# First-sweep row scaling moved from the Vector engine to the Scalar engine, with its semaphores split into three

A Trainium2 kernel in raw Bass, reviewed for correctness before it was run.

## The reference

~~~python
import numpy as np
import jax
import jax.numpy as jnp
def _softmax(x, axis=-1):
    return jax.nn.softmax(x, axis=axis)
def _gelu(x):
    return jax.nn.gelu(x, approximate=True)
def _silu(x):
    return jax.nn.silu(x)
def _sigmoid(x):
    return jax.nn.sigmoid(x)
def _layernorm(x, axis=-1, eps=1e-5):
    m = jnp.mean(x, axis=axis, keepdims=True)
    v = jnp.var(x, axis=axis, keepdims=True)
    return (x - m) / jnp.sqrt(v + eps)
def _scatter_add(tgt, idx, src, axis=0):
    return tgt.at[idx].add(src)
def _segment_sum(src, seg, n):
    return jax.ops.segment_sum(src, seg, n)
kernel_name = 'mk_adj_preln_d2_adj_256_b3ee7e'
def setup_inputs(seed: int = 0):
    np.random.seed(seed)
    _w = jnp.asarray
    def _rec_inputs():
        import jax
        import jax.numpy as jnp
        _gk = jax.random.key(seed)
        x = -0.0005146 + 1 * jax.random.normal(jax.random.fold_in(_gk, 1), (8, 2048, 256), jnp.float32)
        _a = jax.random.bernoulli(jax.random.fold_in(_gk, 2), 0.015625, (8, 2048, 2048))
        _a = jnp.logical_or(_a, jnp.swapaxes(_a, -1, -2))
        _a = jnp.logical_or(_a, jnp.eye(2048, dtype=bool))
        adj = _a.astype(jnp.int32)
        return x, adj
    x, adj = _rec_inputs()
    def _L0_gnn_setup():
        import jax, jax.numpy as jnp
        import numpy as np
        B, N, C, OUT, S = (4, 2048, 256, 256, 25)
        DENSITY = 0.008
        key = jax.random.key(seed)
        kA, kX, kW = jax.random.split(key, 3)
        A = jax.random.bernoulli(kA, DENSITY, (B, N, N)).astype(jnp.int32)
        X = jax.random.normal(kX, (B, N, C), dtype=jnp.float32)
        W = jax.random.normal(kW, (2 * C, OUT), dtype=jnp.float32) * np.float32(1.0 / np.sqrt(2 * C))
        b = jnp.zeros((OUT,), dtype=jnp.float32)
        return {'A': A, 'X': X, 'W': W, 'b': b}
    _L0_gnn_all = _L0_gnn_setup()
    _L0_gnn_in = {k: v for k, v in _L0_gnn_all.items() if k in ('W', 'b', )}
    del _L0_gnn_all
    def _L1_gnn_setup():
        import jax, jax.numpy as jnp
        import numpy as np
        B, N, F_IN, F_OUT = (8, 2048, 256, 256)
        key = jax.random.key(seed)
        k1, k2, k3, k4 = jax.random.split(key, 4)
        inp = jax.random.normal(k1, (B, N, F_IN), dtype=jnp.float32)
        adj = jax.random.randint(k2, (B, N, N), 0, 2, dtype=jnp.int32)
        W = jax.random.normal(k3, (F_IN, F_OUT), dtype=jnp.float32) * (1.414 * (6.0 / (F_IN + F_OUT)) ** 0.5)
        a = jax.random.normal(k4, (2 * F_OUT, 1), dtype=jnp.float32) * (1.414 * (6.0 / (2 * F_OUT + 1)) ** 0.5)
        return {'inp': inp, 'adj': adj, 'W': W, 'a': a}
    _L1_gnn_all = _L1_gnn_setup()
    _L1_gnn_in = {k: v for k, v in _L1_gnn_all.items() if k in ('W', 'a', )}
    del _L1_gnn_all
    return {
        "x": x,
        "adj": adj,
        "L0_gnn_W": _L0_gnn_in["W"],
        "L0_gnn_b": _L0_gnn_in["b"],
        "L1_gnn_W": _L1_gnn_in["W"],
        "L1_gnn_a": _L1_gnn_in["a"],
    }
def reference(x, adj, L0_gnn_W, L0_gnn_b, L1_gnn_W, L1_gnn_a):
    import jax
    import jax.numpy as jnp
    def _L0_gnn_ref(A, X, W, b):
        import jax, jax.numpy as jnp
        import numpy as np
        B, N, C, OUT, S = (4, 2048, 256, 256, 25)
        DENSITY = 0.008
        mask = A != 0
        neg_inf = jnp.float32(-jnp.inf)
        pri = -jnp.arange(N, dtype=jnp.float32)
        scores = jnp.where(mask, pri, neg_inf)
        vals, idx = jax.lax.top_k(scores, S)
        valid = vals > neg_inf
        feats = jax.vmap(lambda x, i: x[i])(X, idx)
        feats = jnp.where(valid[..., None], feats, neg_inf)
        agg = feats.max(axis=2)
        degree = mask.sum(axis=-1)
        agg = jnp.where((degree <= S)[..., None], jnp.maximum(agg, 0.0), agg)
        h = jnp.concatenate([X, agg], axis=-1)
        out = jax.nn.relu(jnp.einsum('bnf,fo->bno', h, W) + b)
        return out
    def _L1_gnn_ref(inp, adj, W, a):
        import jax, jax.numpy as jnp
        import numpy as np
        B, N, F_IN, F_OUT = (8, 2048, 256, 256)
        h = jnp.einsum('bnf,fo->bno', inp, W)
        a1 = a[:F_OUT, 0]
        a2 = a[F_OUT:, 0]
        s1 = h @ a1
        s2 = h @ a2
        e = jax.nn.leaky_relu(s1[:, :, None] + s2[:, None, :], negative_slope=0.4)
        att = jnp.where(adj > 0, e, jnp.float32(-1e+20))
        att = jax.nn.softmax(att, axis=1)
        h_prime = jnp.einsum('bij,bjo->bio', att, h)
        return jax.nn.gelu(h_prime, approximate=False)
    h = jnp.maximum(_layernorm(x, axis=-1), 0.0)
    x = x + _L0_gnn_ref(adj, h, L0_gnn_W, L0_gnn_b)
    h = jnp.maximum(_layernorm(x, axis=-1), 0.0)
    x = x + _L1_gnn_ref(h, adj, L1_gnn_W, L1_gnn_a)
    return x
_drawn_inputs = setup_inputs
def setup_inputs(seed=0):
    import zlib
    import numpy as np
    out = dict(_drawn_inputs(seed))
    spreads = {'L0_gnn_b': (0.0, 0.1)}
    factors = {}
    for name, (base, spread) in spreads.items():
        noise = np.random.default_rng([zlib.crc32(name.encode()), seed]).standard_normal(out[name].shape)
        drawn = base * np.exp(spread * noise) if base else spread * noise
        out[name] = jnp.asarray(drawn.astype(out[name].dtype))
    for name, factor in factors.items():
        out[name] = (out[name] * factor).astype(out[name].dtype)
    return out
~~~

## The kernel before

This version passed the check below.

Parts that the change does not touch are left out, as marked.

~~~python
from contextlib import ExitStack
import concourse.bass as bass
from concourse import mybir
fp32 = mybir.dt.float32
bf16 = mybir.dt.bfloat16
i32 = mybir.dt.int32
u8 = mybir.dt.uint8
ALU = mybir.AluOpType
ACT = mybir.ActivationFunctionType
AX = mybir.AxisListType
P = 128
NB, N, C = 8, 2048, 256
TILES = N // P
HALF = N // 2
KEEP = 25
ROWS = N + 1
WORD = 8
WORDS = N // WORD
CHUNKS = (13, 12)
PAIRS = TILES // 2
N_FIRST = 6
EPS = 1e-5
EXP_AND_LN = 6
SLOPE = 0.4
BLOCKED = 1e30
PIECE = 512
C_ID, C_IOTA = 0, P
C_PACK = C_IOTA + WORD
C_ONE = C_PACK + 16
C_KEY = C_ONE + P
C_COLS = C_KEY + WORDS
class Order:
    def __init__(self, sem):
        self.sem, self.n = sem, 0
    def mark(self, instruction):
        instruction.then_inc(self.sem, 1)
        self.n += 1
        return self.n
def graph_layers(nc, x, adj, W0, b0, W1, a1, const_f, const_i, out):
    ctx = ExitStack()
    with ctx:
        def sb(name, shape, dt):
            return ctx.enter_context(nc.sbuf_tensor(name, shape, dt))
        def ps(name, shape, dt):
            return ctx.enter_context(nc.psum_tensor(name, shape, dt))
        def sem(name):
            return ctx.enter_context(nc.semaphore(name))
        table = [nc.dram_tensor(f"h_table{u}", (ROWS, C), fp32).ap() for u in range(2)]
        edges_t = nc.dram_tensor("edges_t", (NB * N, N), u8).ap()
        p_rest = nc.dram_tensor("p_rest", (TILES, P, HALF), fp32).ap()
        x1_dram = nc.dram_tensor("x1_rows", (NB * N, C), fp32).ap()
# ... lines 52 to 97 left out
        s1_acc = sb("s1_acc", [P, N], fp32)
        h_all = sb("h_all", [P, TILES, C + 1], fp32)
        s1_all = sb("s1_all", [P, N], fp32)
        s2p = sb("s2p", [P, TILES], fp32)
        s2n = sb("s2n", [P, TILES], fp32)
        edge = [sb(f"edge{u}", [P, 2, N], u8) for u in range(2)]
        nbt = sb("nbt", [P, N], bf16)
        val = [sb(f"val{u}", [P, N], fp32) for u in range(2)]
        lk = [sb(f"lk{u}", [P, N], fp32) for u in range(2)]
        hz = [sb(f"hz{u}", [P, C], fp32) for u in range(2)]
        m_t = sb("m_t", [P, 2], fp32)
        m_p = sb("m_p", [P, 2, N // PIECE], fp32)
        m_a = sb("m_a", [P, 2, 2], fp32)
        nb = sb("nb", [P, TILES], fp32)
        za = sb("za", [P, TILES], fp32)
        rz = sb("rz", [P, TILES], fp32)
        xo = sb("xo", [P, 8, C], fp32)
        go = sb("go", [P, 8, C], fp32)
        ps_av = ps("ps_av", [P, 8 * C], fp32)
        ps_n = ps("ps_n", [P, 1024], fp32)
        ps_c = ps("ps_c", [P, 512], fp32)
        ps_l = ps("ps_l", [P, 512], fp32)
        ps_t = ps_l
        sgt = ps_c[:, :].bitcast(bf16)
        words, keyed = ps_c[:, 0:WORDS], ps_c[:, WORDS:2 * WORDS]
        S = {n: sem(n) for n in (
            "consts_in", "weights_in", "bf16_ready", "weights_ready", "ones_ready", "zeros_ready", "zrow_stored",
            "signed", "signs_transposed", "bits_ready", "edges_ready", "edges_stored", "words_done", "words_scaled", "words_read",
            "idx_ready", "stats_ready", "ln_ready", "rs0_ready", "norm_ready", "hn_ready",
            "agg_ready", "cat_transposed", "cat_ready", "out0_done", "y1_ready", "y1_transposed", "h1t_ready",
            "h_done", "h_saved", "h_copied", "s_copied",
            "blocked_ready", "val_ready", "relu_ready", "relu_read", "leaky_ready", "exp_ready", "hz_ready", "av_done",
            "sweep_done", "gelu_done", "xo_in", "res_ready", "out_stored", "order")}
        adj_in = [sem(f"adj_in{u}") for u in range(2)]
        xo_last_in = sem("xo_last_in")
        p_stored = [sem(f"p_stored{u}") for u in range(2)]
        p_in = [sem(f"p_in{u}") for u in range(2)]
        first_in = [sem(f"first_in{m}") for m in range(PAIRS)]
        xn_in = [sem(f"xn_in{u}") for u in range(2)]
        hn_stored = [sem(f"hn_stored{u}") for u in range(2)]
        l_in = [sem(f"l_in{u}") for u in range(2)]
        x1_stored = [sem(f"x1_stored{u}") for u in range(2)]
        edge_in = [sem(f"edge_in{u}") for u in range(2)]
        gathered = [sem(f"gathered{c}") for c in range(len(CHUNKS))]
        maxed = [sem(f"maxed{c}") for c in range(len(CHUNKS))]
        def blocked_of(jj, drain):
            return gb[0][:, 8:12, :].rearrange("p k c -> p (k c)").bitcast(bf16) if drain and jj else nbt
        def lk_of(jj, u, drain):
            return gb[jj][:, 0:8, :].rearrange("p k c -> p (k c)") if drain and u == 0 else lk[jj]
        bn6_first = go[:, 0, 0:6 * TILES].rearrange("p (t s) -> p t s", s=6)
        mv_first = go[:, 1, 0:2 * TILES].rearrange("p (t s) -> p t s", s=2)
        lt_first = go[:, 2, 0:2 * TILES].rearrange("p (s t) -> p s t", s=2)
        ln_first, rs0_first, rs_first, nmr_first = [go[:, 3 + n, 0:TILES] for n in range(4)]
        def firsts(i):
            return i // 32 * 16 + min(i % 32, 16)
        def seconds(i):
            return i // 32 * 16 + max(i % 32 - 16, 0)
        xo_last = ad[0][:, :].bitcast(fp32).rearrange("p (k c) -> p k c", c=C)
        go_last = ad[1][:, :].bitcast(fp32).rearrange("p (k c) -> p k c", c=C)
        def first_rows(m):
            return h_all[:, 2 * m:2 * m + 2, 0:C]
        block = ctx.enter_context(nc.Block())
        @block.sync
        def _(sp):
            def load_adj(a, u):
                sp.dma_start(ad[u][:, :], adj_rows[bass.ds(a * P, P), :]).then_inc(adj_in[u], 16)
            def load_xn(m, dst, loaded):
                sp.dma_start(dst, x_rows[bass.ds(m * 2 * P, 2 * P), :].rearrange("(k p) c -> p k c", p=P)
                             ).then_inc(loaded, 16)
            def store_hn(tb, k, m, u, src):
# ... lines 168 to 170 left out
            def load_l(tb, b, t, u):
                sp.dma_start(xl[u][:, :], x_rows[bass.ds(b * N + t * P, P), :]).then_inc(l_in[u], 16)
                sp.dma_start(hl[u][:, 0, :], table[tb][t * P:(t + 1) * P, :]).then_inc(l_in[u], 16)
            def load_edge(bt_, t, u):
                sp.dma_start(edge[u][:, :, :], edges_t[bass.ds(bt_ * N + (t % 8) * 2 * P, 2 * P), :]
                             .rearrange("(k p) n -> p k n", p=P)).then_inc(edge_in[u], 16)
            sp.dma_start(cf[:, :], const_f[:, 0:C_PACK]).then_inc(S["consts_in"], 16)
# ... lines 178 to 199 left out
            def store_edges(b, q):
# ... lines 201 to 203 left out
                at = 4 * P * (q % 2)
                sp.dma_start(edges_t.rearrange("(b m p) n -> b p m n", p=P, m=TILES)[bass.ds(b, 1)]
                             .rearrange("b p m n -> p (b m) n")[:, :, q * 4 * P:(q + 1) * 4 * P],
                             stage[:, :, at:at + 4 * P]).then_inc(S["edges_stored"], 16)
            store_edges(0, 0)
            def store_p(i, jj):
                sp.wait_ge(S["exp_ready"], firsts(i) + 1)
                sp.wait_ge(p_in[jj], seconds(i) // 2 * 16)
                sp.dma_start(p_rest[i % 32], lk[jj][:, HALF:N]).then_inc(p_stored[jj], 16)
            def load_p(i, jj):
                sp.wait_ge(p_stored[jj], (seconds(i) // 2 + 1) * 16)
                sp.wait_ge(S["av_done"], i)
                sp.dma_start(lk[jj][:, 0:HALF], p_rest[i % 32 - 16]).then_inc(p_in[jj], 16)
            def step(b, tb, t, n, a, l, e, w, last, new, old):
# ... lines 218 to 227 left out
                if e:
# ... lines 229 to 232 left out
                    if w:
                        sp.wait_ge(S["blocked_ready"], (b - 1) * 16 + min(2 * t, 16))
                    load_edge(eb, nt, nt % 2)
                if l and not (b == NB - 1 and t == 15):
                    sp.wait_ge(S["cat_transposed"], v)
                    sp.wait_ge(S["stats_ready"], PAIRS + v)
                    if t == 15:
                        for k in range(2):
                            sp.wait_ge(hn_stored[k], b * 64 + 128)
                        load_l(1 - tb, b + 1, 0, 0)
                    else:
                        load_l(tb, b, t + 1, (t + 1) % 2)
                if old and not before and l:
# ... lines 246 to 251 left out
                if l:
                    sp.wait_ge(S["stats_ready"], PAIRS + v + 1)
                    sp.dma_start(x1_dram[bass.ds(v * P, P), :], x1[u][:, :]).then_inc(x1_stored[u], 16)
                if old and not before and l:
                    store_p(it - 1, 1)
# ... lines 257 to 263 left out
            def load_xo(bt_, h, f):
                sp.wait_ge(S["res_ready"], f)
                for u in range(2):
                    sp.wait_ge(x1_stored[u], bt_ * 128 + 128)
                sp.dma_start(xo[:, :, :], x1_dram[bass.ds(bt_ * N + h * HALF, HALF), :]
                             .rearrange("(k p) c -> p k c", p=P)).then_inc(S["xo_in"], 16)
            def store_out(bt_, h, f):
                sp.wait_ge(S["res_ready"], f + 1)
                sp.dma_start(out_rows[bass.ds(bt_ * N + h * HALF, HALF), :].rearrange("(k p) c -> p k c", p=P),
                             go[:, :, :]).then_inc(S["out_stored"], 16)
            def round_(b, tb, first=False, last=False, drain=False):
                for t in range(TILES // 2 if drain else TILES):
                    step(b, tb, t, n=0 <= t - N_FIRST < PAIRS and not last and not drain, a=not drain and not (last and t >= 10),
                         l=not drain, e=t == 15 or (not first and t < 7),
# ... lines 278 to 304 left out
        def _(pool):
            nc.gpsimd.memset(zeros[:, :], 0.0).then_inc(S["zeros_ready"], 1)
            pool.wait_ge(S["zrow_stored"], 32)
            for b in range(NB):
# ... lines 309 to 311 left out
                for t in range(TILES):
                    g, u, k = b * TILES + t, t % 2, 0
                    pool.wait_ge(S["idx_ready"], g + 1)
                    for c, n in enumerate(CHUNKS):
                        pool.wait_ge(maxed[c], g + 1)
                        for s in range(n):
                            pool.indirect_dma_start(gb[c][:, s + (c > 0), :], None, table[tb],
                                                    bass.IndirectOffsetOnAxis(idx[u][:, k:k + 1], 0)
                                                    ).then_inc(gathered[c], 16)
                            k += 1
        @block.scalar
        def _(act):
# ... lines 324 to 372 left out
            first_norms()
            for a in range(1, 4):
                first_masks(a)
            def blocked(i, k, jj, u, drain):
                act.wait_ge(edge_in[u], k * 16 + 16)
                act.wait_ge(S["val_ready"], firsts(i) - drain)
                nc.scalar.activation(blocked_of(jj, drain)[:, :], edge[u][:, jj, :], ACT.Identity, scale=BLOCKED, bias=-BLOCKED
                                     ).then_inc(S["blocked_ready"], 1)
            def relu_part(i, j, jj, u, drain):
                act.wait_ge(S["val_ready"], firsts(i) + 1)
                if i < (NB - 1) * 32:
                    relu_half(i, j, jj, 0)
                    return
                act.wait_ge(S["av_done"], i - 2 if drain else i)
                act.wait_ge(p_stored[jj], (NB - 1) * PAIRS * 16)
                nc.scalar.activation(lk_of(jj, u, drain)[:, :], val[jj][:, :], ACT.Relu, scale=1 - SLOPE,
                                     bias=s2p[:, bass.ds(j, 1)]).then_inc(S["relu_ready"], 1)
            def relu_half(i, j, jj, half):
                for p in range(half * HALF, half * HALF + HALF, PIECE):
                    k = firsts(i) * (N // PIECE) + p // PIECE
                    if k >= 2 and k % 4 == 1:
                        act.wait_ge(S["leaky_ready"], k // 4)
                    elif k >= 2:
                        act.wait_ge(S["relu_read"], (k - 2) // 4 * 3 + (k - 2) % 4 + 1)
                    nc.scalar.activation(ps_n[:, k % 2 * PIECE:(k % 2 + 1) * PIECE], val[jj][:, p:p + PIECE], ACT.Relu,
                                         scale=1 - SLOPE, bias=s2p[:, bass.ds(j, 1)]).then_inc(S["relu_ready"], 1)
            def exp_part(i, j, jj, u, drain):
                act.wait_ge(S["leaky_ready"], firsts(i) + 1)
                bias, q = nb[:, bass.ds(j, 1)], lk_of(jj, u, drain)
                nc.scalar.activation(q[:, :], q[:, :], ACT.Exp, bias=bias, accum_out=za[:, bass.ds(j, 1)]
                                     ).then_inc(S["exp_ready"], 1)
            def flush(f):
                act.wait_ge(S["sweep_done"], f + 1)
                act.wait_ge(S["out_stored"], f * 16)
                nc.scalar.activation(go[:, :, :], ps_av[:, :].rearrange("p (k c) -> p k c", c=C), ACT.Gelu
                                     ).then_inc(S["gelu_done"], 1)
                load_tables()
            def flush_last():
                act.wait_ge(S["sweep_done"], 2 * NB)
                for k0, k1, accumulators in ((0, 4, ps_n), (4, 6, ps_c), (6, 8, ps_l)):
                    ins = nc.scalar.activation(go_last[:, k0:k1, :], accumulators[:, :].rearrange("p (k c) -> p k c", c=C),
                                               ACT.Gelu)
                ins.then_inc(S["gelu_done"], 1)
            def step(b, i, u, t, n, a, l, new, old, fl, drain):
                v = b * TILES + i * 2 + u
                k = b * PAIRS + i
                it = (b - 1) * 32 + i * 4 + u * 2
                sweep, before = t // 8 % 2, (t - 1) // 8 % 2
                j = i * 4 + u * 2 - 16 * sweep
                j1 = j - 1 if t % 8 else 15
                j2 = j - 2 if t % 8 else 14
                start, rest = new and not sweep, old and not before
                if start:
                    blocked(it, (b - 1) * 4 + i, 0, u, drain and t > 0)
                if rest and not drain:
                    exp_part(it - 2, j2, 0, 1 - u, drain)
                if rest:
                    relu_part(it - 1, j1, 1, 1 - u, drain and t > 0)
                if rest and drain:
                    exp_part(it - 2, j2, 0, 1 - u, drain)
                if l:
                    act.wait_ge(S["cat_transposed"], v + 1)
                    nc.scalar.copy(hcat[:, :, :], ps_t[:, :].rearrange("p (k n) -> p k n", n=P)).then_inc(S["cat_ready"], 1)
                if rest and it - 1 < (NB - 1) * 32:
                    relu_half(it - 1, j1, 1, 1)
                if fl is not None:
                    flush(fl)
                if start:
                    blocked(it + 1, (b - 1) * 4 + i, 1, u, drain)
                if a:
                    sign(k + 2, v + 4, u)
                if l:
                    root(PAIRS + v, u, slice(0 if n else 2, 3))
                if a:
                    evacuate_signs(v + 4, (v + 4) % 8 * P, 0)
                if l:
                    act.wait_ge(S["norm_ready"], PAIRS + v + 1)
                    nc.scalar.activation(y1[:, :], x1[u][:, :], ACT.Relu, bias=nmr[u][:, 2:3], scale=rs[u][:, 2:3]
                                         ).then_inc(S["y1_ready"], 1)
                if a:
                    evacuate_signs(v + 4, (v + 4) % 8 * P, 1)
                if rest and not (drain and new):
                    exp_part(it - 1, j1, 1, 1 - u, drain)
                if l:
                    act.wait_ge(S["y1_transposed"], v + 1)
                    nc.scalar.copy(h1t[:, :, :], ps_t[:, 0:C].rearrange("p (k n) -> p k n", n=P)
                                   ).then_inc(S["h1t_ready"], 1)
                if start:
                    if not t:
                        act.wait_ge(S["s_copied"], b)
                    relu_part(it, j, 0, u, drain)
                if rest and drain and new:
                    exp_part(it - 1, j1, 1, 1 - u, drain)
                if t == 0 and new:
                    act.wait_ge(S["h_saved"], b * TILES)
                    act.wait_ge(S["hz_ready"], (b - 1) * 32)
                    nc.scalar.copy(h_all[:, :, :], h_acc[:, :, :]).then_inc(S["h_copied"], 1)
                if l:
                    act.wait_ge(S["h_done"], v + 1)
                    if not (b == 0):
                        act.wait_ge(S["s_copied"], b)
                        act.wait_ge(S["h_copied"], b)
                    nc.scalar.copy(h_acc[:, bass.ds(i * 2 + u, 1), :].rearrange("p a c -> p (a c)"), ps_l[:, 0:C + 1])
                    nc.scalar.copy(s1_acc[:, bass.ds((i * 2 + u) * P, P)], ps_l[:, 384:384 + P]).then_inc(S["h_saved"], 1)
                if a:
                    scale_words(v + 4)
                if n:
                    norm_pair(PAIRS + v, u, xn[u])
                if start and not drain:
                    relu_half(it, j, 0, 1)
            def round_(b, first=False, last=False, drain=False):
                def pair(i, t0):
                    for u in range(2):
                        t = t0 + u
                        one = b == 1
                        fl = {1: b * 2 - 3, 9: b * 2 - 2}.get(t) if not first and not (one and t == 1) else None
                        step(b, i, u, t, n=0 <= t - N_FIRST < PAIRS and not last and not drain, a=not drain and not (last and t >= 12),
                             l=not drain, new=not first, old=not first and not (one and t == 0), fl=fl, drain=drain)
                for i in range(PAIRS // 2 if drain else PAIRS):
                    pair(i, 2 * i)
            round_(0, first=True)
            round_(1)
            for b in range(2, NB - 1):
                round_(b)
            round_(NB - 1, last=True)
            round_(NB, drain=True)
            step(NB, PAIRS // 2, 0, PAIRS, n=False, a=False, l=False, new=False, old=True, fl=None, drain=True)
            flush(2 * NB - 2)
            flush_last()
        @block.vector
        def _(dve):
            order = S["order"]
            V = nc.vector
            def end_order(o):
                dve.wait_ge(order, o.n)
                dve.sem_clear(order)
            def first_statistics(o):
                for m in range(PAIRS):
                    dve.wait_ge(first_in[m], 16)
                    for k in range(2):
# ... lines 513 to 549 left out
            def search(o, a, u, find_words, find_nodes):
# ... lines 551 to 573 left out
                for r in range(1, 4):
# ... lines 575 to 577 left out
                    if find_nodes:
                        dve.wait_ge(order, nn)
                        nn = o.mark(V.match_replace(work, top2[:, 8 * r - 8:8 * r], nodes if r == 1 else work, 0.0))
                    if find_words and r < 3:
                        dve.wait_ge(order, nw)
# ... lines 583 to 598 left out
            def chunk_max(o, c, g, u=0):
                dve.wait_ge(gathered[c], (g + 1) * (16 * CHUNKS[c]))
                if c > 0:
                    dve.wait_ge(maxed[c - 1], g + 2)
                dst = gb[1][:, 0, :] if c == 0 else hl[u][:, 1, :]
                if c:
                    dve.wait_ge(S["cat_transposed"], g)
# ... lines 606 to 636 left out
            def item_value(o, i, j, jj, drain):
                off = blocked_of(jj, drain)
                if not (i < 2):
                    dve.wait_ge(S["leaky_ready"], firsts(i) - 1)
                dve.wait_ge(S["blocked_ready"], firsts(i) + 1)
                dve.wait_ge(order, o.n)
                for p in range(0, N, PIECE):
                    q = p // PIECE
                    ins = V.tensor_tensor_reduce(out=val[jj][:, p:p + PIECE], in0=off[:, p:p + PIECE],
                                                 in1=s1_all[:, p:p + PIECE], scale=1.0, scalar=-3e38,
                                                 op0=ALU.add, op1=ALU.max, accum_out=m_p[:, jj, q:q + 1])
                ins.then_inc(S["val_ready"], 1)
            def item_bounds(o, i, j):
                dve.wait_ge(S["val_ready"], firsts(i) + 2)
                dve.wait_ge(order, o.n)
                n = o.mark(V.tensor_reduce(m_t[:, :], m_p[:, :, :], AX.X, ALU.max))
                dve.wait_ge(order, n)
                o.mark(V.tensor_scalar(m_a[:, 1, :], m_t[:, :], -SLOPE, None, ALU.mult))
                n = o.mark(V.scalar_tensor_tensor(out=m_a[:, 0, :], in0=m_t[:, :], scalar=SLOPE - 1,
                                                  in1=s2n[:, bass.ds(j, 2)], op0=ALU.mult, op1=ALU.add))
                dve.wait_ge(order, n)
                o.mark(V.scalar_tensor_tensor(out=nb[:, bass.ds(j, 2)], in0=m_a[:, 0, :], scalar=0.0,
                                              in1=m_a[:, 1, :], op0=ALU.min, op1=ALU.add))
            def item_leaky(o, i, jj, u, drain):
                q = lk_of(jj, u, drain)
                if i >= (NB - 1) * 32:
                    dve.wait_ge(S["relu_ready"], (NB - 1) * TILES * (N // PIECE) + firsts(i) - (NB - 1) * TILES + 1)
                    for p in range(0, N, PIECE):
                        ins = V.scalar_tensor_tensor(out=q[:, p:p + PIECE], in0=val[jj][:, p:p + PIECE], scalar=SLOPE,
                                                     in1=q[:, p:p + PIECE], op0=ALU.mult, op1=ALU.add)
                    ins.then_inc(S["leaky_ready"], 1)
                    return
                dve.wait_ge(S["av_done"], i)
                dve.wait_ge(p_stored[jj], firsts(i) // 2 * 16)
                for p in range(0, N, PIECE):
                    k = firsts(i) * (N // PIECE) + p // PIECE
                    dve.wait_ge(S["relu_ready"], k + 1)
                    ins = V.scalar_tensor_tensor(out=q[:, p:p + PIECE], in0=val[jj][:, p:p + PIECE], scalar=SLOPE,
                                                 in1=ps_n[:, k % 2 * PIECE:(k % 2 + 1) * PIECE], op0=ALU.mult, op1=ALU.add)
                    ins.then_inc(S["relu_read"] if p + PIECE < N else S["leaky_ready"], 1)
            def item_rows(o, i, j, jj, sweep):
                if sweep == 0:
                    dve.wait_ge(S["exp_ready"], firsts(i) + 1)
                    n = o.mark(V.reciprocal(rz[:, bass.ds(j, 1)], za[:, bass.ds(j, 1)]))
                    dve.wait_ge(order, n)
                dve.wait_ge(S["av_done"], i)
                V.tensor_scalar(hz[jj][:, :], h_all[:, bass.ds(j, 1), 0:C].rearrange("p a c -> p (a c)"),
                                rz[:, bass.ds(j, 1)], None, ALU.mult).then_inc(S["hz_ready"], 1)
            def flush(o, f):
                dve.wait_ge(S["gelu_done"], f + 1)
                dve.wait_ge(S["xo_in"], f * 16 + 16)
                dve.wait_ge(order, o.n)
                for k in range(0, 8, PIECE // C):
                    ins = V.tensor_tensor(go[:, k:k + PIECE // C, :], go[:, k:k + PIECE // C, :],
                                          xo[:, k:k + PIECE // C, :], ALU.add)
                ins.then_inc(S["res_ready"], 1)
            def flush_last(o):
                dve.wait_ge(S["gelu_done"], 2 * NB)
                dve.wait_ge(xo_last_in, 16)
                dve.wait_ge(order, o.n)
                V.tensor_tensor(go_last, go_last, xo_last, ALU.add).then_inc(S["res_ready"], 1)
            def take_s1(o, b):
                dve.wait_ge(S["h_saved"], b * TILES)
                if not (b == 1):
                    dve.wait_ge(S["val_ready"], (b - 1) * 16)
                o.mark(V.tensor_copy(s1_all[:, :], s1_acc[:, :]))
            def take_s2(o, b):
                o.mark(V.tensor_scalar(s2p[:, :], h_acc[:, :, C], 1 - SLOPE, None, ALU.mult))
                V.tensor_scalar(s2n[:, :], h_acc[:, :, C], SLOPE - 1, None, ALU.mult).then_inc(S["s_copied"], 1)
            def step(o, b, i, u, t, n, words, nodes, l, g, new, old, fl, drain):
                v = b * TILES + i * 2 + u
                it = (b - 1) * 32 + i * 4 + u * 2
                sweep, before = t // 8 % 2, (t - 1) // 8 % 2
                j = i * 4 + u * 2 - 16 * sweep
                j1 = j - 1 if t % 8 else 15
                j2 = j - 2 if t % 8 else 14
                if l:
                    chunk_max(o, 1, v, u)
# ... lines 715 to 721 left out
                if old:
                    if t == 1:
                        dve.wait_ge(S["h_copied"], b)
                    item_rows(o, it - 2, j2, 0, before)
                    if not t:
                        item_rows(o, it - 1, j1, 1, before)
                if old and not drain and not before:
                    item_leaky(o, it - 1, 1, 1 - u, drain)
# ... lines 730 to 755 left out
                if l:
                    normaliser(o, PAIRS + v, u, slice(0 if n else 2, 3))
                if g:
                    chunk_max(o, 0, v + 1)
# ... lines 760 to 769 left out
                if old and t:
                    item_rows(o, it - 1, j1, 1, before)
                if new and not drain and not sweep:
                    item_leaky(o, it, 0, u, drain)
            def round_(b, first=False, last=False, drain=False):
                def pair(i, t0):
                    o = Order(order)
                    for u in range(2):
                        t = t0 + u
                        one = b == 1
                        fl = {1: b * 2 - 3, 9: b * 2 - 2}.get(t) if not first and not (one and t == 1) else None
                        step(o, b, i, u, t, n=0 <= t - N_FIRST < PAIRS and not last and not drain,
                             words=not drain and not (last and t >= 13), nodes=not drain and not (last and t >= 14),
                             l=not drain, g=not drain and not (last and t == 15),
                             new=not first, old=not first and not (one and t == 0), fl=fl, drain=drain)
                    end_order(o)
                for i in range(PAIRS // 2 if drain else PAIRS):
                    pair(i, 2 * i)
            round_(0, first=True)
# ... lines 789 to 793 left out
            o = Order(order)
            step(o, NB, PAIRS // 2, 0, PAIRS, n=False, words=False, nodes=False, l=False, g=False, new=False, old=True,
                 fl=None, drain=True)
            flush(o, 2 * NB - 2)
            flush_last(o)
        @block.tensor
        def _(pe):
            T = nc.tensor
            def transpose_signs(a):
                pe.wait_ge(S["signed"], a + 1)
                pe.wait_ge(S["words_read"], a)
                for half in range(2):
                    pe.wait_ge(S["edges_ready"], 2 * a + half)
                    for m in range(PAIRS):
                        ins = T.transpose(sgt[:, m * P:(m + 1) * P],
                                          sg[:, (half * PAIRS + m) * P:(half * PAIRS + m + 1) * P], identb)
                    ins.then_inc(S["signs_transposed"], 1)
            def make_words(a):
                pe.wait_ge(S["bits_ready"], 2 * a + 2)
                pe.wait_ge(S["edges_ready"], 2 * a + 2)
                for m in range(TILES):
                    T.matmul(words[:, m * 16:(m + 1) * 16], bits[:, m, :], pack, start=True, stop=True)
                T.matmul(keyed, one_row, key_row, start=True, stop=False)
                for m in range(TILES):
                    ins = T.matmul(keyed[:, m * 16:(m + 1) * 16], bits[:, m, :], pack, start=False, stop=m == TILES - 1)
                ins.then_inc(S["words_done"], 1)
            def av(i, jj, u, drain, whole=False, close=False):
                if i % 32 < 16:
                    pe.wait_ge(S["exp_ready"], firsts(i) + 1)
                else:
                    pe.wait_ge(p_in[jj], (seconds(i) // 2 + 1) * 16)
                pe.wait_ge(S["hz_ready"], i + 1)
                for k in range(TILES if whole else PAIRS):
                    ins = T.matmul(accumulator(k), lk_of(jj, u, drain)[:, k * P:(k + 1) * P], hz[jj][:, :],
                                   start=False, stop=False)
                    if close and k == PAIRS - 1:
                        close_sweep()
                ins.then_inc(S["av_done"], 1)
            def accumulator(k):
                if k < 8:
                    return ps_av[:, k * C:(k + 1) * C]
                if k < 12:
                    return ps_n[:, (k - 8) * C:(k - 7) * C]
                if k < 14:
                    return ps_c[:, (k - 12) * C:(k - 11) * C]
                return ps_l[:, (k - 14) * C:(k - 13) * C]
            def last_banks():
                return ps_n[:, 0:512], ps_n[:, 512:1024], ps_c[:, :], ps_l[:, :]
            def open_last():
                pe.wait_ge(S["words_read"], NB * TILES)
                pe.wait_ge(S["edges_ready"], 2 * NB * TILES)
                pe.wait_ge(S["leaky_ready"], (NB - 1) * TILES)
                pe.wait_ge(S["h_saved"], NB * TILES)
                for bank in last_banks():
                    T.matmul(bank, zeros[0:1, 0:P], zeros[0:1, :], start=True, stop=False)
            def close_last():
                for bank in last_banks():
                    ins = T.matmul(bank, zeros[0:1, 0:P], zeros[0:1, :], start=False, stop=True)
                ins.then_inc(S["sweep_done"], 1)
            def open_sweep(f):
                if not (f == 0):
                    pe.wait_ge(S["gelu_done"], f)
                for k in range(4):
                    T.matmul(ps_av[:, k * 512:(k + 1) * 512], zeros[0:1, 0:P], zeros[0:1, :], start=True, stop=False)
# ... lines 858 to 861 left out
            def step(b, i, u, t, a, l, old, drain):
                v = b * TILES + i * 2 + u
                it = (b - 1) * 32 + i * 4 + u * 2
                if l:
                    pe.wait_ge(l_in[u], (b * PAIRS + i) * 32 + 32)
                    pe.wait_ge(maxed[1], v + 2)
                    pe.wait_ge(S["h_saved"], v)
                    for k in range(4):
                        ins = T.transpose(ps_t[:, k * P:(k + 1) * P], hl[u][:, k // 2, k % 2 * P:(k % 2 + 1) * P], ident)
                    ins.then_inc(S["cat_transposed"], 1)
                    pe.wait_ge(S["cat_ready"], v + 1)
                    for k in range(4):
                        T.matmul(ps_l[:, 0:C], hcat[:, k, :], w0[:, k, :], start=k == 0, stop=False)
# ... lines 875 to 883 left out
                if l:
                    pe.wait_ge(S["y1_ready"], v + 1)
                    for k in range(2):
                        ins = T.transpose(ps_t[:, k * P:(k + 1) * P], y1[:, k * P:(k + 1) * P], ident)
# ... lines 888 to 890 left out
                if l:
                    pe.wait_ge(S["h1t_ready"], v + 1)
                    for k in range(2):
                        T.matmul(ps_l[:, 0:C + 1], h1t[:, k, :], w1[:, k, :], start=k == 0, stop=k == 1)
# ... lines 895 to 897 left out
                if old and drain and t:
                    av(it - 1, 1, 1 - u, drain, whole=True, close=t == 8)
                    if t == 8:
                        close_last()
                elif old:
                    av(it - 1, 1, 1 - u, drain)
                    if t % 8 == 0:
                        close_sweep()
            pe.sem_inc(S["av_done"], 1)
            pe.wait_ge(S["bf16_ready"], 1)
            pe.wait_ge(S["ones_ready"], 1)
            pe.wait_ge(S["zeros_ready"], 1)
            for a in range(4):
                transpose_signs(a)
                make_words(a)
            pe.wait_ge(S["consts_in"], 16 * 3)
            pe.wait_ge(S["weights_in"], 16 * 4)
            pe.wait_ge(S["weights_ready"], 1)
            def round_(b, first=False, last=False, drain=False):
                def pair(i, t0):
                    for u in range(2):
                        t = t0 + u
                        step(b, i, u, t, a=not drain and not (last and t >= 12), l=not drain,
                             old=not first and not (b == 1 and t == 0), drain=drain)
                for i in range(PAIRS // 2 if drain else PAIRS):
                    pair(i, 2 * i)
            round_(0, first=True)
# ... lines 925 to 930 left out
def constants():
# ... lines 932 to 940 left out
    i[:, :] = 1 << (WORD - 1 - np.arange(WORD))
    return {"const_f": f, "const_i": i}
def kernel(x, adj, L0_gnn_W, L0_gnn_b, L1_gnn_W, L1_gnn_a):
    import numpy as np
# ... lines 945 to 950 left out
    args = [nc.dram_tensor(k, a.shape, mybir.dt.from_np(a.dtype), kind="ExternalInput").ap() for k, a in arrays.items()]
    out = nc.dram_tensor("out_0", (NB, N, C), fp32, kind="ExternalOutput").ap()
    graph_layers(nc, *args, out)
    return run_bass_kernel_spmd(nc, [arrays], core_ids=[0]).results[0]["out_0"]
~~~

## The change

In the second layer, each item's node rows are multiplied by the reciprocal of the softmax sum before the attention matmuls. The change takes that multiply off the busy Vector engine for first-sweep items and runs it on the Scalar engine; the Vector engine keeps only the reciprocal. `rz_ready` announces the reciprocal, `hz_first` counts rows scaled on the Scalar engine, and `hz_ready` now counts only those scaled on the Vector engine. The second sweep and the drain round stay on the Vector engine.

~~~diff
--- before.py
+++ after.py
@@ -125,9 +125,9 @@
             "signed", "signs_transposed", "bits_ready", "edges_ready", "edges_stored", "words_done", "words_scaled", "words_read",
             "idx_ready", "stats_ready", "ln_ready", "rs0_ready", "norm_ready", "hn_ready",
             "agg_ready", "cat_transposed", "cat_ready", "out0_done", "y1_ready", "y1_transposed", "h1t_ready",
             "h_done", "h_saved", "h_copied", "s_copied",
-            "blocked_ready", "val_ready", "relu_ready", "relu_read", "leaky_ready", "exp_ready", "hz_ready", "av_done",
+            "blocked_ready", "val_ready", "relu_ready", "relu_read", "leaky_ready", "exp_ready", "rz_ready", "hz_first", "hz_ready", "av_done",
             "sweep_done", "gelu_done", "xo_in", "res_ready", "out_stored", "order")}
         adj_in = [sem(f"adj_in{u}") for u in range(2)]
         xo_last_in = sem("xo_last_in")
         p_stored = [sem(f"p_stored{u}") for u in range(2)]
@@ -400,8 +400,13 @@
                 act.wait_ge(S["leaky_ready"], firsts(i) + 1)
                 bias, q = nb[:, bass.ds(j, 1)], lk_of(jj, u, drain)
                 nc.scalar.activation(q[:, :], q[:, :], ACT.Exp, bias=bias, accum_out=za[:, bass.ds(j, 1)]
                                      ).then_inc(S["exp_ready"], 1)
+            def scaled_rows(i, j, jj):
+                act.wait_ge(S["rz_ready"], firsts(i) + 1)
+                act.wait_ge(S["av_done"], i)
+                nc.scalar.mul(hz[jj][:, :], h_all[:, bass.ds(j, 1), 0:C].rearrange("p a c -> p (a c)"), rz[:, bass.ds(j, 1)]
+                              ).then_inc(S["hz_first"], 1)
             def flush(f):
                 act.wait_ge(S["sweep_done"], f + 1)
                 act.wait_ge(S["out_stored"], f * 16)
                 nc.scalar.activation(go[:, :, :], ps_av[:, :].rearrange("p (k c) -> p k c", c=C), ACT.Gelu
@@ -433,8 +438,9 @@
                 if l:
                     act.wait_ge(S["cat_transposed"], v + 1)
                     nc.scalar.copy(hcat[:, :, :], ps_t[:, :].rearrange("p (k n) -> p k n", n=P)).then_inc(S["cat_ready"], 1)
                 if rest and it - 1 < (NB - 1) * 32:
+                    scaled_rows(it - 2, j2, 0)
                     relu_half(it - 1, j1, 1, 1)
                 if fl is not None:
                     flush(fl)
                 if start:
@@ -464,9 +470,10 @@
                 if rest and drain and new:
                     exp_part(it - 1, j1, 1, 1 - u, drain)
                 if t == 0 and new:
                     act.wait_ge(S["h_saved"], b * TILES)
-                    act.wait_ge(S["hz_ready"], (b - 1) * 32)
+                    act.wait_ge(S["hz_first"], (b - 1) * 16)
+                    act.wait_ge(S["hz_ready"], (b - 1) * 16)
                     nc.scalar.copy(h_all[:, :, :], h_acc[:, :, :]).then_inc(S["h_copied"], 1)
                 if l:
                     act.wait_ge(S["h_done"], v + 1)
                     if not (b == 0):
@@ -477,8 +484,10 @@
                 if a:
                     scale_words(v + 4)
                 if n:
                     norm_pair(PAIRS + v, u, xn[u])
+                if rest and it - 1 < (NB - 1) * 32:
+                    scaled_rows(it - 1, j1, 1)
                 if start and not drain:
                     relu_half(it, j, 0, 1)
             def round_(b, first=False, last=False, drain=False):
                 def pair(i, t0):
@@ -676,10 +685,14 @@
                     ins.then_inc(S["relu_read"] if p + PIECE < N else S["leaky_ready"], 1)
             def item_rows(o, i, j, jj, sweep):
                 if sweep == 0:
                     dve.wait_ge(S["exp_ready"], firsts(i) + 1)
-                    n = o.mark(V.reciprocal(rz[:, bass.ds(j, 1)], za[:, bass.ds(j, 1)]))
-                    dve.wait_ge(order, n)
+                    ins = V.reciprocal(rz[:, bass.ds(j, 1)], za[:, bass.ds(j, 1)]).then_inc(S["rz_ready"], 1)
+                    if i < (NB - 1) * 32:
+                        return
+                    dve.wait_ge(S["rz_ready"], firsts(i) + 1)
+                else:
+                    dve.wait_ge(S["rz_ready"], firsts(i))
                 dve.wait_ge(S["av_done"], i)
                 V.tensor_scalar(hz[jj][:, :], h_all[:, bass.ds(j, 1), 0:C].rearrange("p a c -> p (a c)"),
                                 rz[:, bass.ds(j, 1)], None, ALU.mult).then_inc(S["hz_ready"], 1)
             def flush(o, f):
@@ -821,9 +834,14 @@
                 if i % 32 < 16:
                     pe.wait_ge(S["exp_ready"], firsts(i) + 1)
                 else:
                     pe.wait_ge(p_in[jj], (seconds(i) // 2 + 1) * 16)
-                pe.wait_ge(S["hz_ready"], i + 1)
+                if i % 32 < 16 and i < (NB - 1) * 32:
+                    pe.wait_ge(S["hz_first"], firsts(i) + 1)
+                elif i < (NB - 1) * 32:
+                    pe.wait_ge(S["hz_ready"], seconds(i) + 1)
+                else:
+                    pe.wait_ge(S["hz_ready"], firsts(i) + 1)
                 for k in range(TILES if whole else PAIRS):
                     ins = T.matmul(accumulator(k), lk_of(jj, u, drain)[:, k * P:(k + 1) * P], hz[jj][:, :],
                                    start=False, stop=False)
                     if close and k == PAIRS - 1:
~~~

## The check

The check is the build for the chip, then a run in the instruction-level simulator with its race detector on. The run must end, and the outputs must be finite and agree with the reference within bounds. The ways it can end:

A. it passes
B. a data race: two accesses to the same memory (SBUF, PSUM or DRAM) that nothing orders, a PSUM bank conflict among them
C. a semaphore race: a wait that different increments can meet, or an increment or clear that is not ordered with a wait and can change what the wait sees
D. deadlock or hang: instructions wait on each other for ever, whether the build finds the cycle, the simulator stops, or the run times out
E. NaN or inf turns up in an output or on the way
F. wrong values: finite, but they differ from the reference by more than the check allows
G. a read of memory that was never written or still holds another tile's data, or an access out of bounds
H. the build refuses the kernel: no space, an operand or instruction that the hardware rules do not allow, or a check of the builder such as low-precision accumulation
I. the chip stops the program with an error

## The review, before the run

**Counts.** `rest` holds for t = 1..8, because `before` is 1 at t = 0 and t = 9..15. Each such step calls `scaled_rows(it - 2, j2, 0)` and `scaled_rows(it - 1, j1, 1)`, so `hz_first` gains 16 per batch. At t = 8, j is 0 and j2, j1 become 14 and 15, which is right.

The guard `it - 1 < (NB - 1) * 32` is false in the drain from t = 1 on, and at its t = 0 `rest` is false. `hz_first` therefore ends at 7*16 = 112.

`hz_ready` gains 16 per batch from sweep 1, then 16 in the drain. PE waits `seconds(i) + 1` for sweep 1. In the drain it waits `firsts(i) + 1`, which is 112 + k + 1, exactly the count after drain row k. Items 30 and 31 of the last full batch, consumed at drain t = 0, take the `elif` and wait for 111 and 112.

`rz_ready` gains 16 per batch, drain included. Sweep 1 waits `firsts(i)`, which is 16 per finished first sweep. Each of the three semaphores has one incrementing engine working in order, so no wait can be met by the wrong increment.

**`hz[jj]`.** The writers are now ACT and DVE; PE reads. Both writers wait `av_done >= i`. That count starts at 1, so i means av(i-2) has finished. ACT's item 32 waits for 32, which covers av(30), the reader of DVE's last `hz[0]`. DVE's item 16 waits for av(14), which itself waited on `hz_first`. Both hand-overs are ordered through PE.

**`rz` and `za`.** ACT reads `rz` after `rz_ready`. DVE's own later read also waits on `rz_ready`; the Trainium skill's page "VectorE: DVE Perf Modes" says that a same-engine read after a write needs a wait. Rewriting `rz[j]` in the next batch follows `exp_ready` from an ACT instruction issued after the old ACT reads. It also follows ACT's t = 0 wait on `hz_ready`, so the old DVE reads are finished. The same wait protects `za` from an early overwrite.

**`h_all`.** ACT now reads what it wrote itself. After the t = 0 copy, the `l` branch runs `act.wait_ge(S["h_copied"], b)`. DVE also waits for `h_copied` at t = 1 before the reciprocal that ACT needs. Overwriting waits for both counters at `(b - 1) * 16`, which covers all 32 readers.

**Deadlock.** This place deserves the least trust, since ACT now waits on DVE twice per step.

- `scaled_rows(it - 2)` needs DVE's `item_rows(it - 2)`, whose `exp_ready` comes from earlier in the same ACT step. The next call, `relu_half(it - 1, j1, 1, 1)`, already needed `item_leaky(it - 1)`, which DVE runs after those rows. An unseen DVE wait ahead of the rows, the residual flush at t = 1 included, would have hung the old version too.
- `scaled_rows(it - 1)` needs a reciprocal near the end of the DVE step. Only `relu_half(it, j, 0, 1)` follows it on ACT, and that feeds `item_leaky(it)`, after the reciprocal on DVE.
- PE's closing `av(it - 1)` now also waits behind ACT's `h_done` and `scale_words` work. PE issues the feeding matmuls before that `av`, since nothing but `close_sweep` follows it in the step.
- At t = 8 the last `scaled_rows` precedes `close_sweep`; ACT's flush comes in t = 9.
- `load_p(17)` on SP waits for av(15), as before. The `norm_pair` work now ahead of av(15) depends on DVE's `normaliser`, which already preceded av(15).

**Order counter.** The reciprocal is no longer marked in `order`. `end_order` uses `o.n`, so the clear stays balanced. The final step's flush now waits for 0, which is harmless. Steps in sweep 1 never had that implicit wait, so shared helpers cannot depend on it. DVE's dropped `av_done` wait is repeated by the adjacent `item_leaky`.

**Operands.** `nc.scalar.mul` takes a [P, 1] fp32 scale and [P, C] fp32 SBUF operands. The Trainium skill's page "ScalarE: Activation LUTs" allows a per-partition pointer scale and puts copy in every table set. No PSUM is touched, and the fp32 product should agree. Two more semaphores fit.

The remaining doubt is an unseen wait on `hz_ready` that still uses the old numbering; every natural user of `hz` and `h_all` is shown and was converted.

A 0.88, B 0.03, C 0.01, D 0.04, E 0.005, F 0.015, G 0.005, H 0.01, I 0.005

Forecast: A

## The result

The version passed the check. It also gave the right result on a Trainium2 chip.

## An earlier try

An earlier version of this change failed with a semaphore race:

~~~text
SemaphoreRace: PE (I-33124) waits for semaphore $139 hz_ready >= 16, which can be met by DVE (I-20587) (incremented it to 16) and also by Activation (I-13412) (incremented it to 17): on hardware the wait may pass after either.
~~~

From that version to this one:

~~~diff
--- before.py
+++ after.py
@@ -120,19 +120,19 @@
         ps_t = ps_l
         sgt = ps_c[:, :].bitcast(bf16)
         words, keyed = ps_c[:, 0:WORDS], ps_c[:, WORDS:2 * WORDS]
         S = {n: sem(n) for n in (
             "consts_in", "weights_in", "bf16_ready", "weights_ready", "ones_ready", "zeros_ready", "zrow_stored",
             "signed", "signs_transposed", "bits_ready", "edges_ready", "edges_stored", "words_done", "words_scaled", "words_read",
             "idx_ready", "stats_ready", "ln_ready", "rs0_ready", "norm_ready", "hn_ready",
             "agg_ready", "cat_transposed", "cat_ready", "out0_done", "y1_ready", "y1_transposed", "h1t_ready",
             "h_done", "h_saved", "h_copied", "s_copied",
-            "blocked_ready", "val_ready", "relu_ready", "relu_read", "leaky_ready", "exp_ready", "rz_ready", "hz_ready", "av_done",
+            "blocked_ready", "val_ready", "relu_ready", "relu_read", "leaky_ready", "exp_ready", "rz_ready", "hz_first", "hz_ready", "av_done",
             "sweep_done", "gelu_done", "xo_in", "res_ready", "out_stored", "order")}
         adj_in = [sem(f"adj_in{u}") for u in range(2)]
         xo_last_in = sem("xo_last_in")
         p_stored = [sem(f"p_stored{u}") for u in range(2)]
         p_in = [sem(f"p_in{u}") for u in range(2)]
         first_in = [sem(f"first_in{m}") for m in range(PAIRS)]
         xn_in = [sem(f"xn_in{u}") for u in range(2)]
         hn_stored = [sem(f"hn_stored{u}") for u in range(2)]
         l_in = [sem(f"l_in{u}") for u in range(2)]
@@ -399,19 +399,19 @@
             def exp_part(i, j, jj, u, drain):
                 act.wait_ge(S["leaky_ready"], firsts(i) + 1)
                 bias, q = nb[:, bass.ds(j, 1)], lk_of(jj, u, drain)
                 nc.scalar.activation(q[:, :], q[:, :], ACT.Exp, bias=bias, accum_out=za[:, bass.ds(j, 1)]
                                      ).then_inc(S["exp_ready"], 1)
             def scaled_rows(i, j, jj):
                 act.wait_ge(S["rz_ready"], firsts(i) + 1)
                 act.wait_ge(S["av_done"], i)
                 nc.scalar.mul(hz[jj][:, :], h_all[:, bass.ds(j, 1), 0:C].rearrange("p a c -> p (a c)"), rz[:, bass.ds(j, 1)]
-                              ).then_inc(S["hz_ready"], 1)
+                              ).then_inc(S["hz_first"], 1)
             def flush(f):
                 act.wait_ge(S["sweep_done"], f + 1)
                 act.wait_ge(S["out_stored"], f * 16)
                 nc.scalar.activation(go[:, :, :], ps_av[:, :].rearrange("p (k c) -> p k c", c=C), ACT.Gelu
                                      ).then_inc(S["gelu_done"], 1)
                 load_tables()
             def flush_last():
                 act.wait_ge(S["sweep_done"], 2 * NB)
                 for k0, k1, accumulators in ((0, 4, ps_n), (4, 6, ps_c), (6, 8, ps_l)):
@@ -465,19 +465,20 @@
                                    ).then_inc(S["h1t_ready"], 1)
                 if start:
                     if not t:
                         act.wait_ge(S["s_copied"], b)
                     relu_part(it, j, 0, u, drain)
                 if rest and drain and new:
                     exp_part(it - 1, j1, 1, 1 - u, drain)
                 if t == 0 and new:
                     act.wait_ge(S["h_saved"], b * TILES)
-                    act.wait_ge(S["hz_ready"], (b - 1) * 32)
+                    act.wait_ge(S["hz_first"], (b - 1) * 16)
+                    act.wait_ge(S["hz_ready"], (b - 1) * 16)
                     nc.scalar.copy(h_all[:, :, :], h_acc[:, :, :]).then_inc(S["h_copied"], 1)
                 if l:
                     act.wait_ge(S["h_done"], v + 1)
                     if not (b == 0):
                         act.wait_ge(S["s_copied"], b)
                         act.wait_ge(S["h_copied"], b)
                     nc.scalar.copy(h_acc[:, bass.ds(i * 2 + u, 1), :].rearrange("p a c -> p (a c)"), ps_l[:, 0:C + 1])
                     nc.scalar.copy(s1_acc[:, bass.ds((i * 2 + u) * P, P)], ps_l[:, 384:384 + P]).then_inc(S["h_saved"], 1)
                 if a:
@@ -828,19 +829,24 @@
                 T.matmul(keyed, one_row, key_row, start=True, stop=False)
                 for m in range(TILES):
                     ins = T.matmul(keyed[:, m * 16:(m + 1) * 16], bits[:, m, :], pack, start=False, stop=m == TILES - 1)
                 ins.then_inc(S["words_done"], 1)
             def av(i, jj, u, drain, whole=False, close=False):
                 if i % 32 < 16:
                     pe.wait_ge(S["exp_ready"], firsts(i) + 1)
                 else:
                     pe.wait_ge(p_in[jj], (seconds(i) // 2 + 1) * 16)
-                pe.wait_ge(S["hz_ready"], i + 1)
+                if i % 32 < 16 and i < (NB - 1) * 32:
+                    pe.wait_ge(S["hz_first"], firsts(i) + 1)
+                elif i < (NB - 1) * 32:
+                    pe.wait_ge(S["hz_ready"], seconds(i) + 1)
+                else:
+                    pe.wait_ge(S["hz_ready"], firsts(i) + 1)
                 for k in range(TILES if whole else PAIRS):
                     ins = T.matmul(accumulator(k), lk_of(jj, u, drain)[:, k * P:(k + 1) * P], hz[jj][:, :],
                                    start=False, stop=False)
                     if close and k == PAIRS - 1:
                         close_sweep()
                 ins.then_inc(S["av_done"], 1)
             def accumulator(k):
                 if k < 8:
                     return ps_av[:, k * C:(k + 1) * C]
~~~

## Which parts matter

Each of these was run through the same check:

- the change without its part at lines 468 to 468 (from `act.wait_ge(S["hz_ready"], (b - 1) * 32)`) of the kernel before: deadlocked ("DeadlockException: Deadlock detected! / simulate(): machine quiescent with 8 timeline(s) still parked — deadlock: /   core 0 I-13663: parked on SemWait { wait: SyncWait { sync_type: semaphore, id: 140, ant_name: Some("hz_ready"), wait_mode: sem_ge_imm, wait_value: Some(32), wait_reg: None }, receive_overhead_ns: 8 }")
- the change without its part at lines 680 to 825 (from `n = o.mark(V.reciprocal(rz[:, bass.ds(j, 1)], za[:, bass.ds(j, 1)]))`) of the kernel before: deadlocked ("DeadlockException: Deadlock detected! / simulate(): machine quiescent with 8 timeline(s) still parked — deadlock: /   core 0 I-12937: parked on SemWait { wait: SyncWait { sync_type: semaphore, id: 138, ant_name: Some("rz_ready"), wait_mode: sem_ge_imm, wait_value: Some(1), wait_reg: None }, receive_overhead_ns: 4 }")

## Why

**One incrementing engine per count.** The earlier try had the same `scaled_rows`, but it incremented `hz_ready`, and PE waited `pe.wait_ge(S["hz_ready"], i + 1)` for every item. It failed with a semaphore race on `hz_ready >= 16`. In the printed code of that version only `av` makes PE wait on `hz_ready`, so 16 means item 15.

Row 15 is scaled on ACT into `hz[1]`. Row 16 is scaled on DVE into `hz[0]`, and `item_rows` there waits `rz_ready` for 16 and `av_done` for 16. `av_done` starts at 1, so 16 means av(14) has finished. Neither wait needs ACT's row 15. DVE could therefore make the sixteenth increment first, as the message says (DVE to 16, Activation to 17). PE could then read `hz[1]` while it still held row 13.

In this version ACT counts in `hz_first` and DVE in `hz_ready`. Av(15) waits `pe.wait_ge(S["hz_first"], firsts(i) + 1)`, which is 16, and only ACT's row 15 can supply it.

**The renumbered waits.** `hz_ready` now gains 16 per full batch instead of 32. PE uses `seconds(i) + 1` in the second sweep: item 222 waits for 111 and item 223 for 112. Drain item 224 + k uses `firsts(i) + 1`, which is 113 + k.

ACT's guard before refilling `h_all` had to follow. The run that kept `act.wait_ge(S["hz_ready"], (b - 1) * 32)` deadlocked on value 32:

- The waiter is ACT in round 2 at t = 0, ahead of the copy that increments `h_copied`.
- The holder is DVE in the same round. At t = 0 it scales items 30 and 31 and brings `hz_ready` to 16. Its step at t = 1 holds `dve.wait_ge(S["h_copied"], b)`. Its next `hz_ready` increment is item 48 at t = 9.
- ACT waits for counts that lie behind DVE's `h_copied` wait, and that wait needs the copy that lies behind ACT's wait.

The message names no engine. PE's item 63 would also wait for 32, but PE cannot reach it with ACT stopped in round 2.

**The reciprocal's announcement.** ACT's first `scaled_rows` is in round 1 at t = 1, for item 0, and waits `rz_ready >= 1`. The run with the old `item_rows` and old PE wait parked there. Nothing in that program increments `rz_ready`.

**Buffers.** Both writers of `hz[jj]` wait `av_done >= i`, so av(i-2) has finished with the slot before either engine rewrites it. `h_all` is refilled only after `hz_first` and `hz_ready` both reach `(b - 1) * 16`, which covers ACT's and DVE's row-scaling reads.

**What is not settled.** Some new waits look implied by others. DVE's second-sweep `rz_ready` wait is largely repeated by `av_done`, whose matmuls needed the scaled first-sweep rows. ACT's `hz_first` wait at t = 0 is implied by the `hz_ready` wait for every round after the first. Whether the check would pass without either was not run. A lowered or missing `hz_ready` guard was not run. No timing is shown, so nothing says whether the move made the kernel faster.

## On a chip

The result says that this version also gave the right result on a Trainium2 chip, so agreement there is shown, but not over other timings or repeated runs. The Trainium skill's page "VectorE: DVE Perf Modes" says that a same-engine read of a fresh per-partition scalar can be stale on silicon without a wait. The code closes that for `rz` in the drain with `dve.wait_ge(S["rz_ready"], firsts(i) + 1)`.

## The review in hindsight

The forecast was right. The deciding step was the sentence "Each of the three semaphores has one incrementing engine working in order, so no wait can be met by the wrong increment." The earlier try broke exactly that property and failed with a semaphore race.

The counts also hold: 16 per batch on each side, 111 and 112 for the last full batch, and `firsts(i) + 1` in the drain. The check of the `h_all` guard at `(b - 1) * 16` matched the place where keeping the old number deadlocked.

The review put least trust in ACT waiting on DVE, and argued the first of the two calls safe because `relu_half(it - 1, j1, 1, 1)` already needed DVE work placed after the rows. The passing run agrees.

It did not work out why two semaphores are needed at all. Counting item 15 against item 16 would have shown that DVE can run ahead of ACT by one row, and that the split is what keeps row 16 from releasing av(15). This is an omission in the explanation and did not affect the verdict.

## What to carry to other kernels

When part of a job moves to another engine, check whether both engines now increment one semaphore. If nothing orders their increments, a wait for less than the full total can pass on the wrong one, so give each engine its own count. Then renumber every wait on the old semaphore, including guards on buffer reuse far from the moved code: one guard left at 32 per batch, when only 16 arrived, deadlocked here. A new wait also needs its increment added on the other engine; without it the waiter parks at the first trip.
